# A change to a kernel

A Trainium2 kernel in raw Bass. Each change is traced through the code before it is run; then its result is given, and at the end why.

## The inputs

From the reference program:

~~~python
kernel_name = 'mk_adaln_d2_jaxref_r8_6b6791'
~~~

The reference program's inputs, by name, type and shape:

~~~text
L0_attn_x: float32 [1, 1024, 256]
L0_attn_wq: float32 [256, 2048]
L0_attn_bq: float32 [2048]
L0_attn_wkv: float32 [256, 1024]
L0_attn_bkv: float32 [1024]
L0_attn_wo: float32 [2048, 256]
L0_ffn_w_router: float32 [256, 128]
L0_ffn_w_gate: float32 [256, 1024]
L0_ffn_w_up: float32 [256, 1024]
L0_ffn_w_down: float32 [128, 256]
L0_ffn_amplitudes: float32 [128, 8, 2]
L0_ffn_expert_scale: float32 [128]
L0_ffn_shared_w_gate: float32 [256, 256]
L0_ffn_shared_w_up: float32 [256, 256]
L0_ffn_shared_w_down: float32 [256, 256]
L0_c: float32 [1, 256]
L0_wmod: float32 [256, 1536]
L1_attn_Wq: float32 [256, 256]
L1_attn_bq: float32 [256]
L1_attn_Wk: float32 [256, 256]
L1_attn_bk: float32 [256]
L1_attn_Wv: float32 [256, 256]
L1_attn_bv: float32 [256]
L1_attn_Wo: float32 [256, 256]
L1_attn_bo: float32 [256]
L1_ffn_gate_w: float32 [8, 256]
L1_ffn_gate_b: float32 [8]
L1_ffn_w1: bfloat16 [8, 176, 256]
L1_ffn_w2: bfloat16 [8, 256, 176]
L1_ffn_w3: bfloat16 [8, 176, 256]
L1_ffn_sw1: bfloat16 [176, 256]
L1_ffn_sw2: bfloat16 [256, 176]
L1_ffn_sw3: bfloat16 [176, 256]
L1_c: float32 [1, 256]
L1_wmod: float32 [256, 1536]
~~~

## The kernel

This version passes the check below. Parts that the changes do not touch are left out, as marked.

~~~python
from contextlib import ExitStack
import concourse.bass as bass
from concourse import mybir
P = 128
F32 = mybir.dt.float32
BF16 = mybir.dt.bfloat16
U32 = mybir.dt.uint32
ALU = mybir.AluOpType
ACT = mybir.ActivationFunctionType
AX = mybir.AxisListType
LN_EPS = 1e-5
TOP_EPS = 1e-8
GATE_FLOOR = 0.25
def build_program(nc, d, out):
    S, E = d["x"].shape
    NT = S // P
    KE = E // P
    HQ = d["wq"].shape[1] // P
    NG = d["wkv"].shape[1] // (2 * P)
    QPG = HQ // NG
# ... lines 21 to 25 left out
    INTER, NE = 176, 8
    HID = INTER * (NE + 1)
    KH = -(-HID // P)
# ... lines 29 to 31 left out
    with ExitStack() as ctx:
        def sb(name, shape, dt=F32):
            return ctx.enter_context(nc.sbuf_tensor(name, shape, dt))
        def sem(name):
            return ctx.enter_context(nc.semaphore(name))
        x = sb("x", [P, NT, E])
        hT = sb("hT", [P, KE, S])
# ... lines 39 to 48 left out
        tmp = sb("tmp", [P, 2, 512])
        gates = sb("gates", [P, 2, 2, E])
        modcol = sb("modcol", [P, 2, 8])
        ident = sb("ident", [P, P])
# ... lines 53 to 90 left out
        h_hl = slot(0, 1).bitcast(BF16).rearrange("p (w k n) -> p w k n", w=2, k=KE)
# ... lines 92 to 107 left out
        w1b = k_region[:, 0:HID].bitcast(BF16).rearrange("p (k n) -> p k n", k=KE)
        w3b = k_region[:, HID:2 * HID].bitcast(BF16).rearrange("p (k n) -> p k n", k=KE)
        w2b = v_region[:, 0:KH * E // 2].bitcast(BF16).rearrange("p (k n) -> p k n", k=KH)
        w1a_f = v_region[:, 1664:1664 + KE * 4 * E].rearrange("p (k n) -> p k n", k=KE)
        w1a = wo_region[:, 0:KE * 4 * E].bitcast(BF16).rearrange("p (w k n) -> p w k n", w=2, k=KE)
        b1a = wo_region[:, 2048:2048 + 4 * E]
        ropeC = wo_region[:, 3072:3072 + NT * D1].rearrange("p (t n) -> p t n", t=NT)
        ropeS = wo_region[:, 3200:3200 + NT * D1].rearrange("p (t n) -> p t n", t=NT)
        gwf = wo_region[:, 3328:3328 + KE * NE].rearrange("p (k n) -> p k n", k=KE)
        gbB = wo_region[:, 3344:3344 + NE]
        iota1 = wo_region[:, 3352:3352 + NE]
# ... lines 119 to 132 left out
        aT = pt_region[:, 2048:2048 + 512].bitcast(BF16).rearrange("p (b w n) -> p b w n", b=2, w=2)
        ytmp = pt_region[:, 2560:2816]
        gbo = pt_region[:, 2816:3072]
        hc = slot(1, 3)[:, 0:2 * HID].rearrange("p (b n) -> p b n", b=2)
        hcT = slot(3, 5)[:, 0:2 * KH * P].bitcast(BF16).rearrange("p (b w n) -> p b w n", b=2, w=2)
        th1 = slot(5, 6)[:, 0:704].rearrange("p (b n) -> p b n", b=2)
        a1 = slot(5, 6)[:, 704:1408].rearrange("p (b n) -> p b n", b=2)
        cw = slot(6, 7)[:, 0:NT * NE].rearrange("p (t n) -> p t n", t=NT)
        g_s = slot(6, 7)[:, 256:320]
        g_a = slot(6, 7)[:, 320:384]
# ... lines 143 to 145 left out
        g_x = slot(6, 7)[:, 576:640]
        g_i = slot(6, 7)[:, 640:704]
        g_u = slot(6, 7)[:, 704:768].bitcast(U32)
        g_r = slot(6, 7)[:, 768:832]
        psS = ctx.enter_context(nc.psum_tensor("psS", [P, 4, 512], F32))
        psT = ctx.enter_context(nc.psum_tensor("psT", [P, 2, 512], F32))
        psO = ctx.enter_context(nc.psum_tensor("psO", [P, 512], F32))
        psM = ctx.enter_context(nc.psum_tensor("psM", [P, 512], F32))
# ... lines 154 to 157 left out
        loaded = {n: sem("loaded_" + n) for n in names_loaded}
# ... lines 159 to 168 left out
        var_ready = sem("var_ready")
# ... lines 170 to 172 left out
        hT_ready = sem("hT_ready")
        hlo_ready = sem("hlo_ready")
# ... lines 175 to 221 left out
        prod2_ready = sem("prod2_ready")
        prod2_used = sem("prod2_used")
        qkr_ready = sem("qkr_ready")
        av_ready = sem("av_ready")
        shuffled = [sem(f"shuffled{t}") for t in range(NT)]
        a_T = sem("a_T")
        a_hi = sem("a_hi")
# ... lines 229 to 235 stand in the diff
        sq_ready = sem("sq_ready")
        chunk_ps = sem("chunk_ps")
        chunk_tanh = sem("chunk_tanh")
        chunk_used = sem("chunk_used")
        hc_T = sem("hc_T")
        hc_hi = sem("hc_hi")
        hc_lo = sem("hc_lo")
        moe_ps = sem("moe_ps")
        x_out = sem("x_out")
# ... lines 245 to 250 left out
        for u in range(NU):
            chunk_end.append((chunk_end[-1] if u else 0) + len(chunks(unit(u)[0])))
# ... lines 253 to 259 left out
        EXPERTS_LEFT = range(len([1 for n_ in range(NSTEP) if expert_steps(n_)]), NT + 2)
        def at(st_, first):
            i = (st_ - first) // HQ
            return i if st_ >= first and (st_ - first) % HQ == 0 and i < NT else None
        MOD = [(0, 0), (0, 1), (0, 2), (1, 0), (1, 1), (1, 2)]
        MOD_AT = [None] + [NKV + 4 + 5 * n_ for n_ in range(5)]
        WSPLIT = [(NT - 1) * HQ + 1 + 2 * n_ for n_ in range(6)]
# ... lines 267 to 272 stand in the diff
            sp.dma_start(cs[:, :], d["cs"]).then_inc(loaded["cs"], 16)
            xv = d["x"].rearrange("(t p) n -> p t n", p=P)
            wm = [d[f"wmod{n}"].rearrange("(k p) n -> p k n", p=P) for n in range(2)]
            sp.dma_start(wmod[:, 0, :, 0:2 * E], wm[0][:, :, 0:2 * E]).then_inc(loaded["wmod0a"], 16)
            sp.dma_start(x[:, 0:4, :], xv[:, 0:4, :]).then_inc(loaded["xa"], 16)
            sp.dma_start(ident[:, :], d["ident"]).then_inc(loaded["ident"], 16)
# ... lines 279 to 309 left out
            sp.dma_start(w1b, d["w1"].rearrange("(k p) n -> p k n", p=P)).then_inc(loaded["w1"], 16)
            sp.dma_start(w3b, d["w3"].rearrange("(k p) n -> p k n", p=P)).then_inc(loaded["w3"], 16)
            sp.wait_ge(pv, NGR)
            sp.dma_start(w1a_f, d["w1a"].rearrange("(k p) n -> p k n", p=P)).then_inc(loaded["w1a"], 16)
            full = HID // P
            sp.dma_start(w2b[:, 0:full, :], d["w2"][0:full * P, :].rearrange("(k p) n -> p k n", p=P)) \
                .then_inc(loaded["w2"], 16)
            sp.dma_start(w2b[0:HID - full * P, full, :], d["w2"][full * P:HID, :]).then_inc(loaded["w2"], 16)
            sp.wait_ge(wo_done, NT)
            sp.dma_start(b1a, d["b1a"].partition_broadcast(P)).then_inc(loaded["b1a"], 16)
            sp.dma_start(ropeC, d["ropeC"].rearrange("p (t n) -> p t n", t=NT)).then_inc(loaded["rope"], 16)
            sp.dma_start(ropeS, d["ropeS"].rearrange("p (t n) -> p t n", t=NT)).then_inc(loaded["rope"], 16)
            sp.dma_start(gwf, d["gw"].rearrange("(k p) n -> p k n", p=P)).then_inc(loaded["gw"], 16)
            sp.dma_start(gbB, d["gb"].partition_broadcast(P)).then_inc(loaded["gw"], 16)
            sp.dma_start(iota1, d["iota"][:, 0:NE].partition_broadcast(P)).then_inc(loaded["gw"], 16)
# ... lines 325 to 335 left out
            for t in range(NT):
                sp.wait_ge(x_out, t + 1)
# ... lines 338 to 340 left out
        def _(pool):
            g = nc.gpsimd
            n = [0]
            def link(ins):
                n[0] += 1
                ins.then_inc(po_chain, 1)
                pool.wait_ge(po_chain, n[0])
            link(g.memset(mhalf[:, :], -0.5))
            link(g.memset(half[:, :], 0.5))
            pool.wait_ge(var_ready, 1)
            g.tensor_tensor(rstd0[:, :], ve0[:, :], mhalf[:, :], ALU.pow).then_inc(rstd_ready, 1)
            def rstd_of(q):
                pool.wait_ge(var_ready, q - NT + 2)
                g.tensor_tensor(rstd[:, q % 2:q % 2 + 1], ve[:, q % 2:q % 2 + 1], mhalf[:, 0:1], ALU.pow) \
                    .then_inc(rstd_ready, 1)
            for u in range(NU):
# ... lines 357 to 359 left out
                g.tensor_tensor(probs[:, u % 4, 0:w], probs[:, u % 4, 0:w],
                                rinv[:, u % 4:u % 4 + 1].to_broadcast([P, w]), ALU.mult).then_inc(normed, 1)
# ... lines 362 to 364 left out
            def tree_sum(t):
# ... lines 366 to 371 left out
                g.tensor_tensor(mcat[:, b, 0:P], tree[:, 512:640], tree[:, 640:768], ALU.add).then_inc(basis_sum, 1)
            def weigh_values(t):
# ... lines 374 to 380 left out
                g.tensor_tensor(prod2[t % 2][:, 0:2048].rearrange("p (t h d) -> p t h d", t=H1, h=HPE),
                                eb[:, 0:HPE, :].rearrange("p h t -> p t h").unsqueeze(3)
                                .to_broadcast([P, H1, HPE, D1]),
                                vv.unsqueeze(2).to_broadcast([P, H1, HPE, D1]), ALU.mult).then_inc(prod2_ready, 1)
                hm = H1 - HPE - HDV
                g.tensor_tensor(prod2[t % 2][:, 2048:2048 + hm * 256].rearrange("p (h d t) -> p h d t", h=hm, d=D1),
                                eb[:, HPE:H1 - HDV, :].unsqueeze(2).to_broadcast([P, hm, D1, H1]),
                                vv.rearrange("p t d -> p d t").unsqueeze(1).to_broadcast([P, hm, D1, H1]),
                                ALU.mult).then_inc(prod2b_ready, 1)
            for t in range(NT + 2):
                if t == NT + 1:
                    weigh_values(0)
                if t >= 2:
                    rstd_of(2 * NT + t - 2)
                if t < NT:
# ... lines 396 to 407 stand in the diff
            act.wait_ge(loaded["cs"], 16)
            s.activation(cth[:, :], cs[:, :], ACT.Tanh, scale=0.5).then_inc(cond_tanh, 1)
            def norm_out(q, ps, layer, which, halves):
                i = q % NT
                act.wait_ge(xn_T, q + 1)
                for k in range(KE):
                    o = which * 4
                    sh = modcol[:, layer, o + k:o + k + 1]
                    sc_ = modcol[:, layer, o + 2 + k:o + 3 + k]
                    src = ps[:, k * P:(k + 1) * P]
                    s.activation(hT[:, k, i * P:(i + 1) * P], src, ACT.Identity, bias=sh, scale=sc_) \
                        .then_inc(hT_ready, 1)
                    if halves:
                        s.activation(h_hl[:, 0, k, i * P:(i + 1) * P], src, ACT.Identity, bias=sh, scale=sc_) \
                            .then_inc(hT_ready, 1)
            act.wait_ge(mod_done, 1)
            for i in range(NT):
                norm_out(i, psT[:, i % 2, :], 0, 0, False)
            for m in range(NKV):
# ... lines 427 to 431 left out
                else:
                    s.activation(v_hl[:, 0, a, :], tmp[:, m % 2, :], ACT.Copy).then_inc(tmp_used, 1)
            for c in range(4):
                act.wait_ge(wo_loaded[c], 16)
                s.activation(wo_hl[:, 0, 4 * c:4 * c + 4, :], wo_stage[:, c % 2, :, :], ACT.Copy).then_inc(wo_hi, 1)
            def weights_high(n_):
                if n_ < 4:
                    m, k = n_ // 2, n_ % 2
                    act.wait_ge(loaded["wgu"], 32)
                    s.activation(wgu[:, 0, m, k, :], wgu_f[:, m, k, :], ACT.Copy).then_inc(w_hi, 1)
                elif n_ == 4:
                    act.wait_ge(loaded["wsh"], 32)
                    s.activation(wsh[:, 0, :, :], wsh_f, ACT.Copy).then_inc(w_hi, 1)
                else:
                    act.wait_ge(loaded["wdn"], 32)
                    s.activation(wdn[:, 0, 0, :], wdn_f[:, 0, :], ACT.Copy).then_inc(w_hi, 1)
                    s.activation(wdn[:, 0, 1:3, :], wdn_f[:, 1:3, :], ACT.Copy, scale=0.5).then_inc(w_hi, 1)
            nh = [0]
            def attention(st_):
                G = (st_ - 11) // QPG
                if (st_ - 11) % QPG == 0 and 0 <= G < NGR:
# ... lines 453 to 455 left out
                    s.activation(oT[:, 0, (G % NG) * QPG:(G % NG + 1) * QPG, :],
                                 psO[:, :].rearrange("p (h n) -> p h n", h=QPG), ACT.Copy).then_inc(oT_hi, 1)
                if LAG <= st_ < NU + LAG:
                    u = st_ - LAG
                    i, h = unit(u)
                    G = u // QPG
# ... lines 462 to 490 left out
                if (i := at(st_, 33)) is not None:
                    act.wait_ge(coT_ps, i + 1)
                    s.activation(coeffT, psM[:, P:2 * P], ACT.Copy).then_inc(coT_ready, 1)
            def experts0(t):
                for j in range(3):
                    if j == 2:
                        if t >= 2:
                            norm_out(2 * NT + t - 2, psO[:, 256:512], 1, 0, True)
                        if 1 <= t <= NT:
                            b = (t - 1) % 2
                            act.wait_ge(mix_T, t)
                            s.activation(mcT[:, b, 0, :], psT[:, b, 0:384], ACT.Copy).then_inc(mix_hi, 1)
# ... lines 503 to 510 left out
                if 5 <= t < 5 + KE:
                    k = t - 5
                    act.wait_ge(loaded["w1a"], 16)
                    act.wait_ge(wo_done, NT)
                    s.activation(w1a[:, 0, k, :], w1a_f[:, k, :], ACT.Copy).then_inc(w_hi, 1)
# ... lines 516 to 525 left out
            for t in EXPERTS_LEFT:
                if t == NT + 1:
                    head_attention(0)
                    head_attention(1)
                experts0(t)
            for t in range(2, NT + 1):
# ... lines 532 to 542 stand in the diff
                w = 4 if c < 3 else 1
                act.wait_ge(hc_T, m + 1)
                if t >= 2 and c == 0:
                    act.wait_ge(moe_ps, t - 1)
# ... lines 547 to 580 stand in the diff
            n = [0]
            def link(ins):
                n[0] += 1
                ins.then_inc(ve_chain, 1)
                dve.wait_ge(ve_chain, n[0])
            def xn_of(q, mean, rs):
                dve.wait_ge(xn_T, q - 1) if q >= 2 else None
                v.tensor_scalar(xn[:, q % 2, :], x[:, q % NT, :], mean, rs, ALU.subtract, ALU.mult) \
                    .then_inc(xn_ready, 1)
            dve.wait_ge(cond_tanh, 1)
            link(v.scalar_tensor_tensor(out=cth[:, :], in0=cth[:, :], scalar=1.0, in1=cs[:, :],
                                        op0=ALU.add, op1=ALU.mult))
            link(v.tensor_scalar(cth[:, :], cth[:, :], 0.5, None, ALU.mult))
            v.tensor_copy(csB[:, :, :], cth[:, :].unsqueeze(2).to_broadcast([P, 4, P])).then_inc(cond_rows, 1)
# ... lines 595 to 598 left out
            v.tensor_scalar(ve0[:, :], mv[:, :, 1], LN_EPS, None, ALU.add).then_inc(var_ready, 1)
            def modulation_rows(j):
                layer, third = MOD[j]
                dve.wait_ge(mod_ps, j + 1)
                if third == 0:
                    v.tensor_copy(modrow, psO[:, :]).then_inc(mod_rows, 1)
                else:
                    a = 256 if third == 1 else 0
                    gt = 256 - a
                    v.tensor_copy(modrow[:, 0:256], psO[:, a:a + 256]).then_inc(mod_rows, 1)
# ... lines 609 to 615 left out
            def modulation_columns(j):
                layer, third = MOD[j]
                dve.wait_ge(mod_T, j + 1)
                cols = psM[:, :].rearrange("p (b n) -> p b n", n=P)[:, :, 0]
                if third == 0:
                    link(v.tensor_copy(modcol[:, layer, 0:2], cols[:, 0:2]))
                    v.tensor_scalar(modcol[:, layer, 2:4], cols[:, 2:4], 1.0, None, ALU.add).then_inc(mod_done, 1)
                elif third == 1:
                    v.tensor_copy(modcol[:, layer, 4:6], cols[:, 0:2]).then_inc(mod_done, 1)
                else:
                    v.tensor_scalar(modcol[:, layer, 6:8], cols[:, 0:2], 1.0, None, ALU.add).then_inc(mod_done, 1)
# ... lines 627 to 632 left out
            dve.wait_ge(loaded["ident"], 16)
# ... lines 634 to 645 left out
            for m in range(NKV):
# ... lines 647 to 657 left out
                else:
                    v.tensor_tensor(tmp[:, m % 2, :], bank, bvB[:, :], ALU.add).then_inc(tmp_ready, 1)
# ... lines 660 to 667 left out
            link(v.tensor_scalar(mixs[:, :], mixs[:, :], small[:, 18:19], small[:, 16:17], ALU.mult, ALU.mult))
            link(v.tensor_scalar(mixs[:, :], mixs[:, :], 0.5, None, ALU.mult))
            dve.wait_ge(loaded["bq"], 16)
            for m in range(NKV, len(proj)):
                kind, h, nn = proj[m]
                dve.wait_ge(proj_done, m + 1)
                v.scalar_tensor_tensor(out=qT[:, 4 * nn:4 * nn + 4, h, :],
                                       in0=psS[:, m % 4, :].rearrange("p (t n) -> p t n", t=4),
                                       scalar=bq[:, h:h + 1],
                                       in1=peT[:, nn * 512:(nn + 1) * 512].rearrange("p (t n) -> p t n", t=4),
                                       op0=ALU.add, op1=ALU.add).then_inc(q_ready, 1)
                if m == MOD_AT[1]:
                    dve.wait_ge(tmp_used, NKV)
                if m - 1 in MOD_AT:
                    modulation_rows(MOD_AT.index(m - 1))
                if m - 3 in MOD_AT:
                    modulation_columns(MOD_AT.index(m - 3))
                if h % 8 == 7:
                    c = (m - NKV) // 8
# ... lines 687 to 696 stand in the diff
                link(v.tensor_tensor(x[:, i, :], x[:, i, :], tmp[:, 0, 0:E], ALU.add))
                link(v.bn_stats(st[:, q % 2, :], x[:, i, :]))
                link(v.bn_aggr(mv2[:, q % 2, :], st[:, q % 2, :]))
                v.tensor_scalar(ve[:, q % 2:q % 2 + 1], mv2[:, q % 2, 1:2], LN_EPS, None, ALU.add) \
                    .then_inc(var_ready, 1)
            def xn_later(q):
                dve.wait_ge(rstd_ready, q - NT + 2)
                xn_of(q, mv2[:, q % 2, 0:1], rstd[:, q % 2:q % 2 + 1])
            def h_low(q):
                i = q % NT
                dve.wait_ge(hT_ready, 2 * NT + 4 * (q - NT + 1))
                v.tensor_tensor(h_hl[:, 1, :, i * P:(i + 1) * P], hT[:, :, i * P:(i + 1) * P],
                                h_hl[:, 0, :, i * P:(i + 1) * P], ALU.subtract).then_inc(hlo_ready, 1)
            def weights_low(n_):
                if n_ < 4:
                    m, k = n_ // 2, n_ % 2
                    dve.wait_ge(w_hi, n_ + 1)
                    v.tensor_tensor(wgu[:, 1, m, k, :], wgu_f[:, m, k, :], wgu[:, 0, m, k, :], ALU.subtract) \
                        .then_inc(w_lo, 1)
                elif n_ == 4:
                    dve.wait_ge(w_hi, 5)
                    v.tensor_tensor(wsh[:, 1, :, :], wsh_f, wsh[:, 0, :, :], ALU.subtract).then_inc(w_lo, 1)
                else:
                    dve.wait_ge(w_hi, 7)
                    v.tensor_tensor(wdn[:, 1, 0, :], wdn_f[:, 0, :], wdn[:, 0, 0, :], ALU.subtract).then_inc(w_lo, 1)
                    v.scalar_tensor_tensor(out=wdn[:, 1, 1:3, :], in0=wdn_f[:, 1:3, :], scalar=0.5,
                                           in1=wdn[:, 0, 1:3, :], op0=ALU.mult, op1=ALU.subtract).then_inc(w_lo, 1)
# ... lines 724 to 727 left out
            def attention(st_):
# ... lines 729 to 734 left out
                G = (st_ - 11) // QPG
                if (st_ - 11) % QPG == 0 and 0 <= G < NGR:
                    dve.wait_ge(oT_hi, G + 1)
                    hs = slice((G % NG) * QPG, (G % NG + 1) * QPG)
                    v.tensor_tensor(oT[:, 1, hs, :], psO[:, :].rearrange("p (h n) -> p h n", h=QPG),
                                    oT[:, 0, hs, :], ALU.subtract).then_inc(oT_lo, 1)
# ... lines 741 to 748 left out
                if LAG <= st_ < NU + LAG:
                    u = st_ - LAG
                    i, h = unit(u)
                    G = u // QPG
                    for c, k in chunks(i):
                        dve.wait_ge(pT_hi, nl[0] + 1)
                        dst = pT[:, G % 2, :, c:c + k, h % QPG, :]
# ... lines 756 to 831 left out
            def score_products(t):
# ... lines 833 to 858 left out
                v.tensor_tensor(prod1[:, b, :].rearrange("p (d h t) -> p d h t", d=D1, h=H1),
# ... lines 860 to 862 left out
                                .to_broadcast([P, D1, H1, H1]), ALU.mult).then_inc(prod1_ready, 1)
            def softmax_in(t):
                dve.wait_ge(s_sum, t + 1)
                ps = psT[:, t % 2, 0:256].rearrange("p (h t) -> p h t", h=H1)
# ... lines 867 to 883 left out
            def sum_last_heads(t):
# ... lines 885 to 888 left out
                v.tensor_reduce(avr, part2.rearrange("p h d t -> p (h d) t"), AX.X, ALU.add).then_inc(prod2_used, 1)
            def heads_out(t):
# ... lines 891 to 896 left out
                v.tensor_tensor(out4[:, HPE:, :], avr.rearrange("p (h d) -> p h d", h=H1 - HPE), rb[:, HPE:, :],
                                ALU.mult).then_inc(av_ready, 1)
                dve.wait_ge(av_ps, t + 1)
                v.tensor_tensor(out4[:, 0:HPE, :], (psO if b == 0 else psM)[:, 0:HPE * D1]
                                .rearrange("p (h d) -> p h d", h=HPE), rb[:, 0:HPE, :], ALU.mult).then_inc(av_ready, 1)
# ... lines 902 to 914 left out
                for t in expert_steps(st_):
                    experts0(t)
            for t in EXPERTS_LEFT:
                if t == NT + 1:
                    head_attention(0)
                    head_attention(1)
# ... lines 921 to 942 stand in the diff
                link(v.tensor_scalar(gx, gm, 0.0, None, ALU.is_equal))
                link(v.tensor_tensor(gm, gm, gx, ALU.add))
                link(v.reciprocal(gi, gm))
                dve.wait_ge(gexp, 2 * b + 2)
                link(v.tensor_tensor(gc, gc, gx, ALU.add))
                link(v.tensor_tensor(gc, gc, gb_, ALU.mult))
# ... lines 949 to 1035 stand in the diff
            def mm(out_, lhsT, rhs, start, stop):
                return te.matmul(out_, lhsT=lhsT, rhs=rhs, start=start, stop=stop)
            def three(out_, a_hi_, a_lo_, b_hi_, b_lo_, first, last):
                mm(out_, a_hi_, b_hi_, first, False)
                mm(out_, a_hi_, b_lo_, False, False)
                return mm(out_, a_lo_, b_hi_, False, last)
            def modulation_rows(j):
                layer, third = MOD[j]
                if j:
                    pe.wait_ge(mod_done, j)
                for k in range(KE):
                    ins = mm(psO[:, :], csB[:, 2 * layer + k, :], wmod[:, layer, k, third * 512:third * 512 + 512],
                             k == 0, k == KE - 1)
                ins.then_inc(mod_ps, 1)
            def modulation_columns(j):
                layer, third = MOD[j]
                pe.wait_ge(mod_rows, j + 1)
                for b in range(4 if third == 0 else 2):
                    ins = te.transpose(psM[:, b * P:(b + 1) * P], modrow[:, b * P:(b + 1) * P], ident[:, :])
                ins.then_inc(mod_T, 1)
            def norm_T(q, ps):
                pe.wait_ge(xn_ready, q + 1)
                for k in range(KE):
                    ins = te.transpose(ps[:, k * P:(k + 1) * P], xn[:, q % 2, k * P:(k + 1) * P], ident[:, :])
                ins.then_inc(xn_T, 1)
            def h_out(q):
                return 2 * NT + 4 * (q - NT + 1)
            pe.wait_ge(cond_rows, 1)
            pe.wait_ge(loaded["wmod0a"], 16)
            pe.wait_ge(loaded["ident"], 16)
            modulation_rows(0)
            modulation_columns(0)
            for i in range(NT):
                if i >= 2:
                    pe.wait_ge(hT_ready, 2 * (i - 1))
                norm_T(i, psT[:, i % 2, :])
            pe.wait_ge(loaded["wkv"], 16)
            for m in range(len(proj)):
# ... lines 1074 to 1081 left out
                if kind == "k":
                    pe.wait_ge(hT_ready, 2 * 4 * (b + 1))
                if kind == "v":
                    pe.wait_ge(hT_ready, 2 * (a + 1))
# ... lines 1086 to 1105 left out
            def attention(st_):
# ... lines 1107 to 1135 left out
                if 0 <= G < NGR:
# ... lines 1137 to 1143 left out
                    n_ = len(products)
# ... lines 1145 to 1178 left out
            def experts0(t):
                if t == 0:
                    pe.wait_ge(w_lo, 7)
                for j in range(3):
# ... lines 1183 to 1195 left out
                    if t < NT:
                        pe.wait_ge(hlo_ready, t + 1)
                        ts_ = slice(t * P, (t + 1) * P)
# ... lines 1199 to 1210 left out
                if 1 <= t <= NT:
# ... lines 1212 to 1214 left out
                    else:
                        pe.wait_ge(hT_ready, h_out(2 * NT + t - 2))
# ... lines 1217 to 1221 left out
            def qkv(t):
# ... lines 1223 to 1225 left out
                pe.wait_ge(hlo_ready, NT + t + 1)
                if t >= 2:
                    pe.wait_ge(qkv_read, t - 1)
                ts_ = slice(t * P, (t + 1) * P)
# ... lines 1230 to 1238 left out
            def head_attention(t):
                if t < NT:
# ... lines 1241 to 1245 left out
                    identity_sum(psT[:, t % 2, 0:H1 * H1], prod1[:, t % 2, :], H1 * H1).then_inc(s_sum, 1)
                if t + 2 < NT:
                    qkv(t + 2)
                if t >= 2:
                    i = t - 2
                    pe.wait_ge(prod2_ready, i + 1)
                    if i == 0:
                        pe.wait_ge(c_ready, NT)
                        pe.wait_ge(hT_ready, h_out(3 * NT - 1))
                    if i >= 2:
                        pe.wait_ge(av_ready, 2 * (i - 1))
                    identity_sum((psO if i % 2 == 0 else psM)[:, 0:HPE * D1], prod2[i % 2][:, 0:2048], HPE * D1) \
# ... lines 1258 to 1261 left out
                    experts0(t)
            for t in EXPERTS_LEFT:
                if t == NT + 1:
                    qkv(0)
                    qkv(1)
                    head_attention(0)
# ... lines 1268 to 1276 stand in the diff
                        pe.wait_ge(a_lo, t - 1)
                    for k in range(KE):
                        ins = te.transpose(psT[:, b, k * P:(k + 1) * P], mixed_rows[:, t, k * P:(k + 1) * P],
                                           ident[:, :])
                    ins.then_inc(a_T, 1)
# ... lines 1282 to 1350 stand in the diff
def kernel(**inputs):
    import numpy as np
    import concourse.bacc as bacc
    from concourse.bass_utils import run_bass_kernel_spmd
    a = {k: np.asarray(v) for k, v in inputs.items()}
    f32 = np.float32
    S, E, D = 1024, 256, 128
# ... lines 1358 to 1396 left out
~~~

## The check

Each version is built for the chip and then run in the instruction-level simulator with its race detector on. The run must end, and the outputs must be finite and agree with the reference within bounds. A version can fail by a data race, a semaphore race, a deadlock, NaN or inf, wrong values, a read of memory that it has not written, or a refusal by the build. The simulator fills memory that was never written with NaN and refuses most reads of bytes that still belong to an earlier tile. The race detector takes semaphore waits and drains, with what follows from them, as order. Queue order serves between TensorE's matmuls and transposes, except in the row-tile case below; on another engine it does not order a compute instruction's write after an earlier compute instruction's read, whatever the distance. It also counts as data races, when nothing orders them, two engines on one PSUM bank and 32-partition quadrant, reads included; two matmuls from different row tiles of one tiling mode into one bank and quadrant; and two Pool instructions in which different Q7 cores both read or both write the same 16 partitions, the cores being counted from each operand's start partition. A wait on an engine's compute instruction covers its earlier compute instructions. Most reads of SBUF or PSUM bytes last written under another tensor's name are refused, padding included.

## Change 1, to the kernel above

~~~diff
--- before.py
+++ after.py
@@ -229,7 +229,7 @@
         a_lo = sem("a_lo")
         o_ps = sem("o_ps")
         gate_ps = sem("gate_ps")
-        gate_read = sem("gate_read")
+        o_read = sem("o_read")
         gexp = sem("gexp")
         gabs = sem("gabs")
         sp_ready = sem("sp_ready")
@@ -267,6 +267,14 @@
         HPE = 8
         HDV = 2
         NCH = NE // 2 + 1
+        TAIL = [(w, None) for w in range(NT)]
+        for n_ in range((NT + 2) * NCH):
+            TAIL.append((n_ // NCH, n_ % NCH))
+            if n_ % 2 == 1 and n_ < 8:
+                TAIL.append((NT + n_ // 2, None))
+        RB = [(0, 2), (2, NT)]
+        TB = [(0, 2), (2, 4), (4, NT)]
+        HALFWAY, LATE = (1, 3), (1, 4)
         block = ctx.enter_context(nc.Block())
         @block.sync
         def _(sp):
@@ -396,12 +404,23 @@
                     tree_sum(t)
             for t in range(1, NT):
                 weigh_values(t)
-            for t in range(NT):
-                rstd_of(3 * NT + t)
-            for b in range(2):
-                pool.wait_ge(sp_ready, b + 1)
-                bs = slice(32 * b, 32 * b + 32)
+            def root(n_):
+                pool.wait_ge(sp_ready, 1 if n_ == 0 else 2)
+                bs = slice(NE * TB[n_][0], NE * TB[n_][1])
                 g.tensor_tensor(g_r[:, bs], g_c[:, bs], half[:, bs], ALU.pow).then_inc(sq_ready, 1)
+            for t in range(NT + 4):
+                if 2 <= t < NT + 2:
+                    rstd_of(3 * NT + t - 2)
+                if t >= 4:
+                    i = t - 4
+                    its = slice(i * P, (i + 1) * P)
+                    pool.wait_ge(hT_ready, 2 * NT + 4 * (2 * NT + i + 1))
+                    g.tensor_tensor(h_hl[:, 1, :, its], hT[:, :, its], h_hl[:, 0, :, its], ALU.subtract) \
+                        .then_inc(hlo_ready, 1)
+                if t == NT - 1:
+                    root(0)
+            root(1)
+            root(2)
         @block.scalar
         def _(act):
             s = nc.scalar
@@ -532,11 +551,11 @@
                 head_attention(t)
             def router_exp(b):
                 act.wait_ge(gabs, 2 * b + 1)
-                bs = slice(32 * b, 32 * b + 32)
+                bs = slice(NE * RB[b][0], NE * RB[b][1])
                 s.activation(g_b[:, bs], g_a[:, bs], ACT.Exp, scale=-1.0).then_inc(gexp, 1)
             def router_ln(b):
                 act.wait_ge(gabs, 2 * b + 2)
-                bs = slice(32 * b, 32 * b + 32)
+                bs = slice(NE * RB[b][0], NE * RB[b][1])
                 s.activation(g_c[:, bs], g_a[:, bs], ACT.Ln).then_inc(gexp, 1)
             def hidden_high(t, c):
                 m = 4 * t + c
@@ -547,34 +566,34 @@
                 rows_ = P if c < 3 else HID - 12 * P
                 s.activation(hcT[0:rows_, t % 2, 0, c * 512:c * 512 + w * P],
                              psT[0:rows_, m % 2, 0:w * P], ACT.Copy).then_inc(hc_hi, 1)
-            for t in range(NT + 5):
-                if t < NT:
-                    act.wait_ge(a_T, t + 1)
-                    s.activation(aT[:, t % 2, 0, :], psT[:, t % 2, 0:E], ACT.Copy).then_inc(a_hi, 1)
-                if 3 <= t < NT + 3:
-                    norm_out(3 * NT + t - 3, psM[:, 256:512], 1, 1, True)
-                if t == NT + 1:
-                    router_exp(0)
-                if t == NT + 2:
-                    router_ln(0)
-            for t in range(NT + 1):
-                if t == 1:
-                    router_exp(1)
-                if t == 2:
-                    router_ln(1)
-                for j in range(NCH):
-                    if j >= 2 and t >= 1:
+            for t, j in TAIL:
+                if j is None:
+                    if t < NT:
+                        act.wait_ge(a_T, t + 1)
+                        s.activation(aT[:, t % 2, 0, :], psT[:, t % 2, 0:E], ACT.Copy).then_inc(a_hi, 1)
+                    if 3 <= t < NT + 3:
+                        norm_out(3 * NT + t - 3, psM[:, 256:512], 1, 1, True)
+                    if t == 5:
+                        router_exp(0)
+                    if t == 6:
+                        router_ln(0)
+                    if t == NT + 3:
+                        router_exp(1)
+                else:
+                    if j >= 2 and 1 <= t <= NT:
                         hidden_high(t - 1, j - 2)
                     if t < NT:
                         p = NCH * t + j
-                        w = 2 * INTER if j < 4 else INTER
+                        w = 2 * INTER if j < NCH - 1 else INTER
                         act.wait_ge(chunk_ps, p + 1)
                         if p >= 2:
                             act.wait_ge(chunk_used, p - 1)
                         s.activation(th1[:, p % 2, 0:w], psS[:, 2 * (p % 2), 0:w], ACT.Tanh, scale=0.5) \
                             .then_inc(chunk_tanh, 1)
-                if t >= 1:
-                    hidden_high(t - 1, 3)
+                    if (t, j) == HALFWAY:
+                        router_ln(1)
+                    if j == NCH - 1 and 1 <= t <= NT:
+                        hidden_high(t - 1, 3)
         @block.vector
         def _(dve):
             v = nc.vector
@@ -687,10 +706,15 @@
                     dve.wait_ge(wo_hi, c + 1)
                     v.tensor_tensor(wo_hl[:, 1, 4 * c:4 * c + 4, :], wo_stage[:, c % 2, :, :],
                                     wo_hl[:, 0, 4 * c:4 * c + 4, :], ALU.subtract).then_inc(wo_lo, 1)
-            def residual(q, ps, layer, which, ready, value, last=False):
+            def residual(q, ps, layer, which, ready, value, last=False, read=None):
                 i = q % NT
                 dve.wait_ge(ready, value)
-                link(v.tensor_tensor(tmp[:, 0, 0:E], ps, gates[:, layer, which, :], ALU.mult))
+                ins = v.tensor_tensor(tmp[:, 0, 0:E], ps, gates[:, layer, which, :], ALU.mult)
+                if read is None:
+                    link(ins)
+                else:
+                    ins.then_inc(read, 1)
+                    dve.wait_ge(read, value)
                 if last:
                     v.tensor_tensor(x[:, i, :], x[:, i, :], tmp[:, 0, 0:E], ALU.add).then_inc(x_out, 1)
                     return
@@ -921,22 +945,22 @@
                 experts0(t)
             for t in range(2, NT + 3):
                 head_attention(t)
-            def tiles(a, b):
-                return a[:, 32 * b:32 * b + 32].rearrange("p (t e) -> p t e", e=NE)
+            def tiles(a, t0, t1):
+                return a[:, NE * t0:NE * t1].rearrange("p (t e) -> p t e", e=NE)
             def router_abs(b):
-                bs = slice(32 * b, 32 * b + 32)
-                dve.wait_ge(gate_ps, 4 * (b + 1))
+                bs = slice(NE * RB[b][0], NE * RB[b][1])
+                dve.wait_ge(gate_ps, RB[b][1])
                 if b == 0:
                     dve.wait_ge(loaded["gw"], 48)
-                link(v.tensor_copy(g_s[:, bs], (psS[:, 0, 0:32] if b == 0 else psO[:, 0:32])))
+                link(v.tensor_copy(g_s[:, bs], psM[:, bs]))
                 v.scalar_tensor_tensor(out=g_a[:, bs], in0=g_s[:, bs], scalar=-1.0, in1=g_s[:, bs],
                                        op0=ALU.mult, op1=ALU.max).then_inc(gabs, 1)
             def router_one(b):
-                bs = slice(32 * b, 32 * b + 32)
+                bs = slice(NE * RB[b][0], NE * RB[b][1])
                 dve.wait_ge(gexp, 2 * b + 1)
                 v.tensor_scalar(g_a[:, bs], g_b[:, bs], 1.0, None, ALU.add).then_inc(gabs, 1)
             def router_softplus(b):
-                bs = slice(32 * b, 32 * b + 32)
+                bs = slice(NE * RB[b][0], NE * RB[b][1])
                 ga, gb_, gc, gm, gx, gi = (a[:, bs] for a in (g_a, g_b, g_c, g_m, g_x, g_i))
                 dve.wait_ge(gabs, 2 * b + 2)
                 link(v.tensor_scalar(gm, ga, -1.0, None, ALU.add))
@@ -949,87 +973,89 @@
                 link(v.tensor_tensor(gc, gc, gi, ALU.mult))
                 v.scalar_tensor_tensor(out=gc, in0=g_s[:, bs], scalar=0.0, in1=gc, op0=ALU.max, op1=ALU.add) \
                     .then_inc(sp_ready, 1)
-            def router_top2(b):
-                bs = slice(32 * b, 32 * b + 32)
-                dve.wait_ge(sq_ready, b + 1)
-                link(v.tensor_tensor(tiles(g_x, b), tiles(g_r, b), gbB.unsqueeze(1).to_broadcast([P, 4, NE]), ALU.add))
-                for t in range(4 * b, 4 * b + 4):
+            def router_top2(n_):
+                t0, t1 = TB[n_]
+                bs = slice(NE * t0, NE * t1)
+                dve.wait_ge(sq_ready, n_ + 1)
+                link(v.tensor_tensor(tiles(g_x, t0, t1), tiles(g_r, t0, t1),
+                                     gbB.unsqueeze(1).to_broadcast([P, t1 - t0, NE]), ALU.add))
+                for t in range(t0, t1):
                     e8 = slice(t * NE, (t + 1) * NE)
                     v.max(g_m[:, e8], g_x[:, e8]).then_inc(ve_chain, 1)
                     n[0] += 1
                 dve.wait_ge(ve_chain, n[0])
-                for t in range(4 * b, 4 * b + 4):
+                for t in range(t0, t1):
                     e8 = slice(t * NE, (t + 1) * NE)
                     v.max_index(g_u[:, e8], g_m[:, e8], g_x[:, e8]).then_inc(ve_chain, 1)
                     n[0] += 1
                 dve.wait_ge(ve_chain, n[0])
                 link(v.tensor_copy(g_i[:, bs], g_u[:, bs]))
                 for k, dst in enumerate((g_a, g_b)):
-                    link(v.tensor_tensor(tiles(dst, b), iota1.unsqueeze(1).to_broadcast([P, 4, NE]),
-                                         tiles(g_i, b)[:, :, k:k + 1].to_broadcast([P, 4, NE]), ALU.is_equal))
+                    link(v.tensor_tensor(tiles(dst, t0, t1), iota1.unsqueeze(1).to_broadcast([P, t1 - t0, NE]),
+                                         tiles(g_i, t0, t1)[:, :, k:k + 1].to_broadcast([P, t1 - t0, NE]),
+                                         ALU.is_equal))
                 link(v.tensor_tensor(g_a[:, bs], g_a[:, bs], g_b[:, bs], ALU.add))
-                link(v.scalar_tensor_tensor(out=cw[:, 4 * b:4 * b + 4, :], in0=tiles(g_r, b), scalar=0.5,
-                                            in1=tiles(g_a, b), op0=ALU.mult, op1=ALU.mult))
-            link(v.tensor_tensor(gbo, b1a[:, 3 * E:4 * E], gates[:, 1, 0, :], ALU.mult))
-            for t in range(NT + 5):
+                link(v.scalar_tensor_tensor(out=cw[:, t0:t1, :], in0=tiles(g_r, t0, t1), scalar=0.5,
+                                            in1=tiles(g_a, t0, t1), op0=ALU.mult, op1=ALU.mult))
+            def projection_step(t):
+                if 3 <= t < NT + 3:
+                    xn_later(3 * NT + t - 3)
                 if t < NT:
                     dve.wait_ge(a_hi, t + 1)
                     v.tensor_tensor(aT[:, t % 2, 1, :], psT[:, t % 2, 0:E], aT[:, t % 2, 0, :], ALU.subtract) \
                         .then_inc(a_lo, 1)
+                if t == 6:
+                    router_one(0)
                 if 2 <= t < NT + 2:
                     i = t - 2
-                    link(v.tensor_tensor(x[:, i, :], x[:, i, :], gbo, ALU.add))
-                    residual(3 * NT + i, psO[:, 0:E] if i % 2 == 0 else psS[:, 1, 0:E], 1, 0, o_ps, i + 1)
-                if 3 <= t < NT + 3:
-                    xn_later(3 * NT + t - 3)
-                if 4 <= t < NT + 4:
-                    h_low(3 * NT + t - 4)
-                if t == NT:
+                    residual(3 * NT + i, psO[:, 0:E], 1, 0, o_ps, i + 1, read=o_read)
+                if t == 5:
                     router_abs(0)
-                if t == NT + 2:
-                    router_one(0)
+                if t == 7:
+                    router_softplus(0)
                 if t == NT + 3:
-                    router_softplus(0)
-                if t == NT + 4:
-                    router_top2(0)
-            for t in range(NT + 2):
+                    router_abs(1)
+                    router_one(1)
+            def expert_step(t, j):
                 b = t % 2
-                if t == 0:
-                    router_abs(1)
-                if t == 2:
-                    router_one(1)
-                if t == 3:
+                if t < NT:
+                    p = NCH * t + j
+                    w = 2 * INTER if j < NCH - 1 else INTER
+                    dve.wait_ge(chunk_tanh, p + 1)
+                    link(v.scalar_tensor_tensor(out=a1[:, p % 2, 0:w], in0=th1[:, p % 2, 0:w], scalar=1.0,
+                                                in1=psS[:, 2 * (p % 2), 0:w], op0=ALU.add, op1=ALU.mult))
+                    if j == 0 and t in [t0 for t0, _ in TB]:
+                        router_top2([t0 for t0, _ in TB].index(t))
+                    if t >= 2 and j == 0:
+                        dve.wait_ge(hc_T, 4 * (t - 1))
+                    for m in range(w // INTER):
+                        e = 2 * j + m
+                        lo = m * INTER
+                        ins = v.scalar_tensor_tensor(
+                            out=hc[:, b, e * INTER:(e + 1) * INTER], in0=a1[:, p % 2, lo:lo + INTER],
+                            scalar=cw[:, t, e:e + 1] if e < NE else 0.5,
+                            in1=psS[:, 2 * (p % 2) + 1, lo:lo + INTER], op0=ALU.mult, op1=ALU.mult)
+                    ins.then_inc(chunk_used, 1)
+                if j == 1 and t >= 2:
+                    residual(t - 2, psO[:, 0:E], 1, 1, moe_ps, t - 1, last=True)
+                if j >= 1 and 1 <= t <= NT:
+                    c = j - 1
+                    m = 4 * (t - 1) + c
+                    w = 4 if c < 3 else 1
+                    rows_ = P if c < 3 else HID - 12 * P
+                    dve.wait_ge(hc_hi, m + 1)
+                    o = c * 512
+                    v.tensor_tensor(hcT[0:rows_, 1 - b, 1, o:o + w * P], psT[0:rows_, m % 2, 0:w * P],
+                                    hcT[0:rows_, 1 - b, 0, o:o + w * P], ALU.subtract).then_inc(hc_lo, 1)
+                if (t, j) == HALFWAY:
                     router_softplus(1)
-                if t == 4:
-                    router_top2(1)
-                for j in range(NCH):
-                    if t < NT:
-                        p = NCH * t + j
-                        w = 2 * INTER if j < NCH - 1 else INTER
-                        dve.wait_ge(chunk_tanh, p + 1)
-                        link(v.scalar_tensor_tensor(out=a1[:, p % 2, 0:w], in0=th1[:, p % 2, 0:w], scalar=1.0,
-                                                    in1=psS[:, 2 * (p % 2), 0:w], op0=ALU.add, op1=ALU.mult))
-                        if t >= 2 and j == 0:
-                            dve.wait_ge(hc_T, 4 * (t - 1))
-                        for m in range(w // INTER):
-                            e = 2 * j + m
-                            lo = m * INTER
-                            ins = v.scalar_tensor_tensor(
-                                out=hc[:, b, e * INTER:(e + 1) * INTER], in0=a1[:, p % 2, lo:lo + INTER],
-                                scalar=cw[:, t, e:e + 1] if e < NE else 0.5,
-                                in1=psS[:, 2 * (p % 2) + 1, lo:lo + INTER], op0=ALU.mult, op1=ALU.mult)
-                        ins.then_inc(chunk_used, 1)
-                    if j == 1 and t >= 2:
-                        residual(t - 2, psO[:, 0:E], 1, 1, moe_ps, t - 1, last=True)
-                    if j >= 1 and 1 <= t <= NT:
-                        c = j - 1
-                        m = 4 * (t - 1) + c
-                        w = 4 if c < 3 else 1
-                        rows_ = P if c < 3 else HID - 12 * P
-                        dve.wait_ge(hc_hi, m + 1)
-                        o = c * 512
-                        v.tensor_tensor(hcT[0:rows_, 1 - b, 1, o:o + w * P], psT[0:rows_, m % 2, 0:w * P],
-                                        hcT[0:rows_, 1 - b, 0, o:o + w * P], ALU.subtract).then_inc(hc_lo, 1)
+            link(v.tensor_tensor(gbo, b1a[:, 3 * E:4 * E], gates[:, 1, 0, :], ALU.mult))
+            link(v.tensor_tensor(x[:, :, :], x[:, :, :], gbo.unsqueeze(1).to_broadcast([P, NT, E]), ALU.add))
+            for t, j in TAIL:
+                if j is None:
+                    projection_step(t)
+                else:
+                    expert_step(t, j)
         @block.tensor
         def _(pe):
             te = nc.tensor
@@ -1268,9 +1294,7 @@
                 experts0(t)
             for t in range(1, NT + 2):
                 head_attention(t)
-            pe.wait_ge(loaded["mixed"], 32)
-            pe.wait_ge(loaded["gw"], 48)
-            for t in range(NT + 4):
+            def projection_step(t):
                 if t < NT:
                     b = t % 2
                     if t >= 2:
@@ -1282,69 +1306,74 @@
                 if 1 <= t <= NT:
                     i = t - 1
                     pe.wait_ge(a_lo, i + 1)
-                    if i >= 2:
-                        pe.wait_ge(var_ready, 2 * NT + i)
+                    if i >= 1:
+                        pe.wait_ge(o_read, i)
                     for k in range(KE):
                         ks = slice(k * P, (k + 1) * P)
-                        ins = three(psO[:, 0:E] if i % 2 == 0 else psS[:, 1, 0:E], aT[:, i % 2, 0, ks],
-                                    aT[:, i % 2, 1, ks], w1a[:, 0, k, 3 * E:4 * E], w1a[:, 1, k, 3 * E:4 * E],
-                                    k == 0, k == KE - 1)
+                        ins = three(psO[:, 0:E], aT[:, i % 2, 0, ks], aT[:, i % 2, 1, ks], w1a[:, 0, k, 3 * E:4 * E],
+                                    w1a[:, 1, k, 3 * E:4 * E], k == 0, k == KE - 1)
                     ins.then_inc(o_ps, 1)
-                if 3 <= t < NT + 3:
-                    if t >= 4:
-                        pe.wait_ge(hT_ready, h_out(3 * NT + t - 4))
-                    norm_T(3 * NT + t - 3, psM[:, 256:512])
                 if 4 <= t < NT + 4:
                     i = t - 4
                     pe.wait_ge(hT_ready, h_out(3 * NT + i))
-                    if i == 4:
-                        pe.wait_ge(var_ready, 2 * NT + 2 + 6)
                     for k in range(KE):
-                        ins = mm((psS[:, 0, :] if i < 4 else psO)[:, (i % 4) * NE:(i % 4 + 1) * NE],
-                                 hT[:, k, i * P:(i + 1) * P], gwf[:, k, :], k == 0, k == KE - 1)
+                        ins = mm(psM[:, i * NE:(i + 1) * NE], hT[:, k, i * P:(i + 1) * P], gwf[:, k, :],
+                                 k == 0, k == KE - 1)
                     ins.then_inc(gate_ps, 1)
-            for n_, m in (("w1", 16), ("w3", 16), ("w2", 32)):
-                pe.wait_ge(loaded[n_], m)
-            pe.wait_ge(gabs, 1)
-            pe.wait_ge(var_ready, 3 * NT + 1)
-            for t in range(NT + 2):
-                for j in range(NCH):
-                    if t < NT:
-                        pe.wait_ge(hlo_ready, 2 * NT + t + 1)
-                        ts_ = slice(t * P, (t + 1) * P)
-                        p = NCH * t + j
-                        w = 2 * INTER if j < NCH - 1 else INTER
-                        if p >= 2:
-                            pe.wait_ge(chunk_used, p - 1)
-                        for m, wt in enumerate((w1b, w3b)):
-                            for k in range(KE):
-                                wcol = wt[:, k, 2 * INTER * j:2 * INTER * j + w]
-                                mm(psS[:, 2 * (p % 2) + m, 0:w], h_hl[:, 0, k, ts_], wcol, k == 0, False)
-                                ins = mm(psS[:, 2 * (p % 2) + m, 0:w], h_hl[:, 1, k, ts_], wcol, False, k == KE - 1)
-                        ins.then_inc(chunk_ps, 1)
-                    if j == 0 and t >= 2:
-                        i = t - 2
-                        pe.wait_ge(hc_lo, 4 * (i + 1))
-                        pe.wait_ge(gabs, 3)
-                        if i >= 1:
-                            pe.wait_ge(x_out, i)
-                        for e in range(KH):
-                            w = min(P, HID - e * P)
-                            for w_ in range(2):
-                                ins = mm(psO[:, 0:E], hcT[0:w, i % 2, w_, e * P:(e + 1) * P], w2b[0:w, e, :],
-                                         e == 0 and w_ == 0, e == KH - 1 and w_ == 1)
-                        ins.then_inc(moe_ps, 1)
-                    if j >= 1 and 1 <= t <= NT:
-                        i, c = t - 1, j - 1
-                        m = 4 * i + c
-                        pe.wait_ge(chunk_used, NCH * t)
-                        if m >= 2:
-                            pe.wait_ge(hc_lo, m - 1)
-                        for e in range(4 * c, min(4 * c + 4, KH)):
-                            w = min(P, HID - e * P)
-                            ins = te.transpose(psT[0:w, m % 2, (e % 4) * P:(e % 4 + 1) * P],
-                                               hc[:, i % 2, e * P:e * P + w], ident[:, :])
-                        ins.then_inc(hc_T, 1)
+                if 3 <= t < NT + 3:
+                    if t == 3 + RB[0][1]:
+                        pe.wait_ge(gabs, 1)
+                    norm_T(3 * NT + t - 3, psM[:, 256:512])
+            def expert_step(t, j):
+                if t < NT:
+                    if (t, j) == (0, 0):
+                        for n_, m in (("w1", 16), ("w3", 16), ("w2", 32)):
+                            pe.wait_ge(loaded[n_], m)
+                    pe.wait_ge(hlo_ready, 2 * NT + t + 1)
+                    ts_ = slice(t * P, (t + 1) * P)
+                    p = NCH * t + j
+                    w = 2 * INTER if j < NCH - 1 else INTER
+                    if p >= 2:
+                        pe.wait_ge(chunk_used, p - 1)
+                    for m, wt in enumerate((w1b, w3b)):
+                        for k in range(KE):
+                            wcol = wt[:, k, 2 * INTER * j:2 * INTER * j + w]
+                            mm(psS[:, 2 * (p % 2) + m, 0:w], h_hl[:, 0, k, ts_], wcol, k == 0, False)
+                            ins = mm(psS[:, 2 * (p % 2) + m, 0:w], h_hl[:, 1, k, ts_], wcol, False, k == KE - 1)
+                    ins.then_inc(chunk_ps, 1)
+                if j == 0 and t >= 2:
+                    i = t - 2
+                    pe.wait_ge(hc_lo, 4 * (i + 1))
+                    if i == 0:
+                        pe.wait_ge(o_read, NT)
+                    else:
+                        pe.wait_ge(x_out, i)
+                    for e in range(KH):
+                        w = min(P, HID - e * P)
+                        for w_ in range(2):
+                            ins = mm(psO[:, 0:E], hcT[0:w, i % 2, w_, e * P:(e + 1) * P], w2b[0:w, e, :],
+                                     e == 0 and w_ == 0, e == KH - 1 and w_ == 1)
+                    ins.then_inc(moe_ps, 1)
+                if j >= 1 and 1 <= t <= NT:
+                    i, c = t - 1, j - 1
+                    m = 4 * i + c
+                    pe.wait_ge(chunk_used, NCH * t)
+                    if m == 0:
+                        pe.wait_ge(a_lo, NT)
+                    if m >= 2:
+                        pe.wait_ge(hc_lo, m - 1)
+                    for e in range(4 * c, min(4 * c + 4, KH)):
+                        w = min(P, HID - e * P)
+                        ins = te.transpose(psT[0:w, m % 2, (e % 4) * P:(e % 4 + 1) * P],
+                                           hc[:, i % 2, e * P:e * P + w], ident[:, :])
+                    ins.then_inc(hc_T, 1)
+            pe.wait_ge(loaded["mixed"], 32)
+            pe.wait_ge(loaded["gw"], 48)
+            for t, j in TAIL:
+                if j is None:
+                    projection_step(t)
+                else:
+                    expert_step(t, j)
 _INS = ["x", "cs", "wmod0", "wmod1", "wq", "bq", "wkv", "bk", "bv", "wo", "peT", "ident", "mask", "iota",
         "wr", "wg", "wu", "wd", "swg", "swu", "swd", "amp", "escale", "w1a", "b1a", "ropeC", "ropeS",
         "gw", "gb", "w1", "w3", "w2"]
~~~

### Trace

1. The hunks, in order.
 - Semaphores: `gate_read` becomes `o_read`.
 - Constants: `TAIL`, `RB`, `TB`, `HALFWAY`, `LATE`.
 - Pool: `root(n_)` over `TB`; one loop of `rstd_of`, the last eight h-low subtractions (`h_hl`, `hT`, `hlo_ready`) and `root`.
 - Scalar: router slices by `RB`; the two old loops become one walk over `TAIL`, with `router_exp(1)` at `t == NT + 3` and `router_ln(1)` at `HALFWAY`.
 - Vector `residual`: an optional `read` semaphore.
 - Vector router: gate columns read from `psM`; top-2 in three ranges.
 - Vector tail: `projection_step`, `expert_step`, one add of `gbo` to all of `x`, a walk over `TAIL`.
 - PE: the output projection stays in `psO`, gates go to `psM[:, 0:64]`, new waits on `o_read`, `gabs` and `a_lo`, a walk over `TAIL`.

2. `TAIL` by hand, with S=1024, NT=8, NE=8, NCH=5. It starts P0 to P7. Then for n_ = 0..49 an E step, and after n_ = 1, 3, 5, 7 the steps P8, P9, P10, P11. The sequence is P0..P7, E(0,0), E(0,1), P8, E(0,2), E(0,3), P9, E(0,4), E(1,0), P10, E(1,1), E(1,2), P11, E(1,3), E(1,4), and so on. Scalar, Vector and PE all walk this one list.

3. Does `hlo_ready` have racing producers, now that Vector makes the first 16 increments and Pool the last 8? Pool's first one follows `pool.wait_ge(hT_ready, 2 * NT + 4 * (2 * NT + i + 1))`, which for i=0 is 16+68=84. That value needs `norm_out(24)`, hence `xn_T`, hence Vector's `xn_ready` for q=24, which comes after Vector's earlier h-low work. The chain orders them, and the same chain covers PE's older reads of `h_hl`. Closed.

4. Does `psM` meet two engines at once? At PE P5 gate i=1 waits `hT_ready` for q=25, so Scalar's reads are over. `router_abs(0)` waits `gate_ps` 2 and reads `psM[:, 0:16]`. PE then waits `gabs` 1 before `norm_T(26)`, and `gabs` 1 follows the linked copy. Each gate i precedes `norm_T` of 25+i on PE's queue. The second group read waits `gate_ps` 8, after PE's last `psM` write. The Trainium skill's PSUM page says that `first_mm` clears only bits, not data, so the older gate columns survive later starts and transposes in the same bank. Closed.

5. Is `psO` safe with a single buffer? PE waits `o_read` i before group i, and `residual` increments `o_read` on the instruction that reads `psO`. At P8 group i=7 needs `o_read` 7, given by Vector's P8 residual i=6, which needs only `o_ps` 7 from PE P7. The first expert output waits `o_read` 8. This place holds.

6. The first router group for hangs: Vector P5 gives `gabs` 1, Scalar P5 runs `router_exp(0)`, Vector P6 gives `gabs` 2 after `gexp` 1, Scalar P6 runs `router_ln(0)`, and Vector P7 gives `sp_ready` 1. Pool at t=7 runs `root(0)` after `rstd_of(29)` and h-low i=3, both available by then. Vector E(0,0) waits `sq_ready` 1 in `router_top2(0)`. No cycle here.

7. The same question for the second group. Scalar, in P11: `if t == NT + 3: router_exp(1)`, whose first line is `act.wait_ge(gabs, 2 * b + 1)`, that is `gabs` >= 3. The increments of `gabs` are router_abs(0) (1), router_one(0) (2), then router_abs(1) (3). The third stands in Vector's P11, `if t == NT + 3: router_abs(1)`. Vector reaches P11 only after E(1,2).

8. Can Vector finish E(1,2)? With t=1, j=2 it runs `if j >= 1 and 1 <= t <= NT`: c=1, m=4*0+1=1, `dve.wait_ge(hc_hi, m + 1)`, so `hc_hi` >= 2. `hc_hi` is incremented only in Scalar's `hidden_high`. Scalar calls it under `if j >= 2 and 1 <= t <= NT: hidden_high(t - 1, j - 2)`:
 - E(1,2) calls `hidden_high(0, 0)`, giving `hc_hi` 1;
 - E(1,3) calls `hidden_high(0, 1)`, giving `hc_hi` 2.
 Scalar's P11 stands between those two steps. The one-step lag is harmless where no blocking projection step lies between: Vector's E(1,1) waits `hc_hi` 1, which Scalar gives at the head of E(1,2), with no P step between.

9. The cycle, then: Scalar sits in P11 on `gabs` >= 3 with `gabs` at 2. Vector sits in E(1,2) on `hc_hi` >= 2 with `hc_hi` at 1. Scalar's next `hc_hi` increment is behind its wait, and Vector's next `gabs` increment is behind its own. Could another engine release either? PE and Pool increment neither semaphore in the printed code. PE can go through P11, where gate i=7 needs only `norm_out(31)` from Scalar's P10. It then stops in E(1,3), p=8, on `chunk_used` >= 7 at the latest; Vector has already given 8 there (the increment for E(1,2) precedes the `hc_hi` wait), so PE passes this and stops instead on `hc_lo` >= 1 satisfied by E(1,1), then later on `chunk_used`. None of PE's progress helps Scalar or Vector.

10. Does the run get that far? P8 to P10 on Scalar hold only `norm_out(29)` to `norm_out(31)`, which need `xn_later` at the start of Vector's same P step and PE's `norm_T`. Vector P8 to P10 need `o_ps` 7 and 8, already on PE's path. PE E(1,1) waits `chunk_used` 5 and `a_lo` 8, both earlier. Pool's remaining `rstd_of` and h-low steps follow the same order. The three engines therefore arrive at the stop in step 9.

11. Remaining places, briefly. `residual` with `read` waits `o_read` before reading `tmp`, so that read is ordered. The whole-`x` add is linked before use. Moving h-low to Pool uses SBUF operands starting at partition 0, legal for GpSimd. `psT` reuse by `hc` transposes is guarded by `a_lo` 8.

12. Weighing: no race or refusal was found in the projection part, and the mutual wait between Scalar's P11 and Vector's E(1,2) depends on program order alone, so every schedule meets it. The forecast is a hang, with `gabs` at 2 and `hc_hi` at 1.

Verdict before the run: it deadlocks (chance of passing: 3 in 100).

### Result

The version deadlocked.

~~~text
DeadlockException: Deadlock detected!
simulate(): machine quiescent with 23 timeline(s) still parked — deadlock:
  core 0 I-127: parked on SemWait { wait: SyncWait { sync_type: semaphore, id: 224, ant_name: Some("x_out"), wait_mode: sem_ge_imm, wait_value: Some(1), wait_reg: None }, receive_overhead_ns: 0 }
  core 0 I-1952: parked on SemWait { wait: SyncWait { sync_type: semaphore, id: 214, ant_name: Some("gabs"), wait_mode: sem_ge_imm, wait_value: Some(3), wait_reg: None }, receive_overhead_ns: 8 }
  core 0 I-4609: parked on SemWait { wait: SyncWait { sync_type: semaphore, id: 221, ant_name: Some("hc_hi"), wait_mode: sem_ge_imm, wait_value: Some(2), wait_reg: None }, receive_overhead_ns: 7 }
[cut]
~~~

## Trying a fix

Step 9 found this fault: I-1952 is Scalar's `router_exp(1)` on `gabs` 3, I-4609 Vector's E(1,2) on `hc_hi` 2, and I-127 awaits `x_out` 1. The message is cut there. `router_exp(1)` must follow `hidden_high(0, 1)`, so `HALFWAY` takes it, ahead of `router_ln(1)`.

~~~diff
--- before.py
+++ after.py
@@ -578,6 +578,4 @@
                     if t == 6:
                         router_ln(0)
-                    if t == NT + 3:
-                        router_exp(1)
                 else:
                     if j >= 2 and 1 <= t <= NT:
@@ -592,4 +590,5 @@
                             .then_inc(chunk_tanh, 1)
                     if (t, j) == HALFWAY:
+                        router_exp(1)
                         router_ln(1)
                     if j == NCH - 1 and 1 <= t <= NT:
~~~

Scalar now gives `hc_hi` 2 and `chunk_tanh` 9 before it waits for `gabs` 3. Vector passes E(1,2), gives `gabs` 3, takes `gexp` 3 and gives `gabs` 4; `router_ln(1)` then gives `gexp` 4, before `router_softplus(1)` needs it. `hc_hi` 3 follows from E(1,4). No count changes. A race in a left-out region, hidden by the hang, is the main risk. Chance of passing: 85 in 100.

The patched version passed the check.

The run confirms that the mutual wait is gone and nothing behind it fails the check; the patched version was not run on a chip. The patch cures the fault. It gives up `router_exp(1)` inside P11, so Vector's `router_one(1)` there now waits for Scalar's E(1,3). "`router_exp(1)` must follow `hidden_high(0, 1)`" is too strong: Vector's `router_abs(1)` could instead move ahead of its `hc_hi` wait in E(1,2).

## Why change 1 failed

The deciding rule comes from the code: each engine meets its waits in program order, so two waits on two engines never end when the increment that each needs stands behind the other wait.

In the passing kernel the expert loop held no projection steps: `router_exp(1)` stood at the head of `t == 1`, and Vector's `router_abs(1)` came at `t == 0`.

A chip would hang too: the Trainium skill's page on debugging hangs names unsatisfiable semaphore waits as a cause. No chip run is shown.

The trace in hindsight. Steps 7 to 9 decided it.

Step 9 is false about where PE stops. "It then stops in E(1,3), p=8, on `chunk_used` >= 7" is retracted in the same step, since 8 is already given. The replacement, "then later on `chunk_used`", is wrong too. E(1,4) asks `chunk_used` 8, which is met; PE then stops at its transpose with m=3 on `hc_lo` >= 2, because Vector's second `hc_lo` lies behind its own stopped wait. The finding does not depend on this.

The result agrees with step 10's claim that the run gets that far. The no-race findings of steps 3, 4, 5 and 11 are supported by the patched version passing with those lines unchanged.

To carry over. When several engines' separate loops are merged into one interleaved step list, check for each blocking wait that its producer does not first wait, directly or through another engine, on something that the blocked engine issues only after that wait.
